# A change to a kernel

A Trainium2 kernel in raw Bass. Each change is traced through the code before it is run; then its result is given, and at the end why.

## The inputs

From the reference program:

~~~python
kernel_name = 'mk_dlrm_tower_d1_rec_r8_6635b7'
~~~

The reference program's inputs, by name, type and shape:

~~~text
r_dense_x: float32 [2048, 128]
ids: int32 [2048, 26]
tbl_0: float32 [125000, 128]
tbl_1: float32 [1000, 128]
tbl_2: float32 [12500, 128]
tbl_3: float32 [12500, 128]
tbl_4: float32 [12500, 128]
tbl_5: float32 [1000, 128]
tbl_6: float32 [12500, 128]
tbl_7: float32 [1250, 128]
tbl_8: float32 [1000, 128]
tbl_9: float32 [12500, 128]
tbl_10: float32 [1250, 128]
tbl_11: float32 [1250, 128]
tbl_12: float32 [1000, 128]
tbl_13: float32 [1000, 128]
tbl_14: float32 [1000, 128]
tbl_15: float32 [1250, 128]
tbl_16: float32 [12500, 128]
tbl_17: float32 [12500, 128]
tbl_18: float32 [12500, 128]
tbl_19: float32 [1250, 128]
tbl_20: float32 [1250, 128]
tbl_21: float32 [1000, 128]
tbl_22: float32 [1250, 128]
tbl_23: float32 [1250, 128]
tbl_24: float32 [1000, 128]
tbl_25: float32 [1000, 128]
W_top1: float32 [479, 512]
b_top1: float32 [512]
W_top2: float32 [512, 256]
b_top2: float32 [256]
W_top3: float32 [256, 1]
~~~

## The kernel

This version passes the check below. Lines that stand in the diff are not repeated here, as marked.

~~~python
from contextlib import ExitStack
import numpy as np
import concourse.bass as bass
from concourse import mybir
P = 128
B = 2048
D = 128
NF = 27
DENSE = 26
QUAD = 32
# ... lines 11 to 17 stand in the diff
COLUMN_OF = GATHERED + [DENSE] + ONEHOT
NG = len(GATHERED)
NO = len(ONEHOT)
# ... lines 21 to 34 stand in the diff
PITCH = NF + HALF
# ... lines 36 to 41 stand in the diff
ALU = mybir.AluOpType
ACT = mybir.ActivationFunctionType
def pair_order():
    return [(g, (g + k) % NF) for g in range(NF) for k in range(1, HALF + 1)]
def top1_row_order():
    first = {}
    for i in range(NF):
        for j in range(i + 1, NF):
            first[(i, j)] = len(first)
    rows = []
    for a, b in pair_order():
# ... lines 53 to 59 stand in the diff
        def psum(name, shape):
            return ctx.enter_context(nc.psum_tensor(name, shape, F32))
# ... lines 62 to 103 stand in the diff
        transposed = sem("transposed")
# ... lines 105 to 110 stand in the diff
        z1_turned = sem("z1_turned")
        z2_wrapped = sem("z2_wrapped")
        pairs_ready = sem("pairs_ready")
# ... lines 114 to 141 stand in the diff
                body(2 * i + 1, 1, False)
                body(2 * i + 2, 0, False)
            body(PAIRS - 1, (PAIRS - 1) % 2, True)
# ... lines 145 to 167 stand in the diff
            with nc.allow_non_contiguous_dma(reason="small vectors, one element per partition"):
# ... lines 169 to 192 stand in the diff
                                    pattern=[[-1, P]], channel_multiplier=1).then_inc(ident_ready, 1)
            def pair(p, par, last):
# ... lines 195 to 504 stand in the diff
        "b1": inputs["b_top1"],
        "w2": inputs["W_top2"],
        "b2": inputs["b_top2"],
        "w3": inputs["W_top3"],
    }
    for f in range(26):
        laid[f"tbl_{f}"] = inputs[f"tbl_{f}"]
    arrays, aps = {}, {}
    for name, a in laid.items():
        a = np.ascontiguousarray(a)
        arrays["in_" + name] = a
        aps[name] = nc.dram_tensor("in_" + name, a.shape, mybir.dt.from_np(a.dtype), kind="ExternalInput").ap()
    out = nc.dram_tensor("out_y", (B, 1), F32, kind="ExternalOutput").ap()
    tables = [aps.pop(f"tbl_{f}") for f in range(26)]
    build(nc, out=out, tables=tables, **aps)
    r = run(nc, [arrays], core_ids=[0])
    return r.results[0]["out_y"]
~~~

## The check

Each version is built for the chip and then run in the instruction-level simulator with its race detector on. The run must end, and the outputs must be finite and agree with the reference within bounds. A version can fail by a data race, a semaphore race, a deadlock, NaN or inf, wrong values, a read of memory that it has not written, or a refusal by the build. The simulator fills memory that was never written with NaN and refuses most reads of bytes that still belong to an earlier tile.

## Change 1, to the kernel above

~~~diff
--- before.py
+++ after.py
@@ -11,7 +11,7 @@
 SPG = P // QUAD
 GROUPS = P // SPG
 TILES = B // P
-PAIRS = B // (2 * P)
+PAIRS = TILES // 2
 S2 = 2 * P
 ONEHOT = [1, 5, 8, 12, 13, 14]
 GATHERED = [f for f in range(26) if f not in ONEHOT]
@@ -21,14 +21,11 @@
 OH_ROWS = 1000
 OH_K = 8
 OH_P = OH_ROWS // OH_K
-OH_FILLS = NO // 2
-RING = 2 * OH_K
 TCH = 4
-T_FILLS = (NG + 1 + TCH - 1) // TCH
-FRONT = 2 * T_FILLS + OH_FILLS
-GCHUNKS = 4
-CG = GROUPS // GCHUNKS
-BACK = 6
+TF = (NG + TCH - 1) // TCH
+GC = 4
+CG = GROUPS // GC
+BK = 4
 NPAIR = NF * (NF - 1) // 2
 HALF = (NF - 1) // 2
 TOP = NF - HALF
@@ -36,6 +33,7 @@
 ZK = 3
 ZP = NPAIR // ZK
 H1, H2 = 512, 256
+M1, M2 = H1 // P, H2 // P
 F32 = mybir.dt.float32
 F32R = mybir.dt.float32r
 I32 = mybir.dt.int32
@@ -53,7 +51,19 @@
         i, j = sorted((COLUMN_OF[a], COLUMN_OF[b]))
         rows.append(first[(i, j)])
     return rows + list(range(NPAIR, NPAIR + D))
-def build(nc, dense, ids, ids_t, w1, b1, w2, b2, w3, out, tables):
+def tile_steps(u, first, last):
+    tabs = [] if last else list(range(NO))[u * ((NO + 1) // 2):(u + 1) * ((NO + 1) // 2)]
+    o = [[("O", m)] for m in tabs] + [[]] * 4
+    mlp = not (first and u == 0)
+    z, l1, l2, l3 = ([("Z", 0)], [("L", 1)], [("L", 2)], [("L", 3)]) if mlp else ([], [], [], [])
+    t = [[("T", c)] for c in range(TF)]
+    g = [[("G", c)] for c in range(GC)]
+    if last and u == 1:
+        order = [t[0], t[1], z, t[2], l1, t[3], l2, l3] + t[4:] + g
+    else:
+        order = [t[0], t[1], o[0], t[2], t[3], o[1], z] + t[4:] + [l1, o[2], l2, o[3], g[0], g[1], l3, g[2], g[3]]
+    return [step for part in order for step in part]
+def build(nc, dense_t, ids, ids_t, w1, b1, w2, b2, w3, out, tables):
     with ExitStack() as ctx:
         def sb(name, shape, dt=F32):
             return ctx.enter_context(nc.sbuf_tensor(name, shape, dt))
@@ -62,42 +72,43 @@
         def sem(name):
             return ctx.enter_context(nc.semaphore(name))
         ct = sb("ct", [P, 4, GROUPS, SPG, QUAD])
-        gat = sb("gat", [P, 2, NG + 1, D])
+        gat = sb("gat", [P, 2, NG, D])
         idx = sb("idx", [P, 2, 26], I32)
         idb = sb("idb", [P, NO, S2], I32)
         tab_hi = sb("tab_hi", [P, NO, OH_K, D], F32R)
         tab_lo = sb("tab_lo", [P, NO, OH_K, D], F32R)
-        ring = sb("ring", [P, RING, S2], F32R)
+        ring = sb("ring", [P, 2, OH_K, S2], F32R)
         rowid_i = sb("rowid_i", [P, OH_K], I32)
         rowid = sb("rowid", [P, OH_K])
         ident = sb("ident", [P, P])
         z1 = sb("z1", [P, GROUPS, NF])
         z2 = sb("z2", [P, NF, PITCH])
-        zc = sb("zc", [P, 2, NPAIR])
-        zt = sb("zt", [P, 2, ZK, S2])
-        dt = sb("dt", [P, 2, S2])
+        zc = sb("zc", [P, NPAIR])
+        zt = sb("zt", [P, ZK, P])
+        dt = sb("dt", [P, 4, P])
         w1z = sb("w1z", [P, ZK, H1])
         w1d = sb("w1d", [P, H1])
-        w2s = sb("w2s", [P, H1 // P, H2])
-        w3s = sb("w3s", [P, H2 // P])
-        b1s = sb("b1s", [P, H1 // P])
-        b2s = sb("b2s", [P, H2 // P])
-        h1 = sb("h1", [P, H1 // P, S2])
-        h2 = sb("h2", [P, H2 // P, S2])
-        yrow = sb("yrow", [1, 2, S2])
-        front = psum("front", [P, 2, 512])
+        w2s = sb("w2s", [P, M1, H2])
+        w3s = sb("w3s", [P, M2])
+        b1s = sb("b1s", [P, M1])
+        b2s = sb("b2s", [P, M2])
+        h1 = sb("h1", [P, M1, P])
+        h2 = sb("h2", [P, M2, P])
+        yrow = sb("yrow", [1, P])
+        front = psum("front", [P, 2, TCH, P])
+        prod = psum("prod", [P, 2, S2])
         gram = psum("gram", [P, 2, CG, P])
-        back = psum("back", [P, 2, 512])
+        back = psum("back", [P, 512])
         ids_in = [sem(f"ids_in{i}") for i in range(2)]
-        dense_in = [sem(f"dense_in{i}") for i in range(2)]
-        gathered = [sem(f"gathered{i}") for i in range(2)]
-        idb_in = [sem(f"idb_in{i}") for i in range(OH_FILLS)]
-        table_in = [sem(f"table_in{i}") for i in range(NO)]
+        dense_in = [sem(f"dense_in{i}") for i in range(4)]
+        gathered = [[sem(f"gathered{i}_{c}") for c in range(TF)] for i in range(2)]
+        idb_in = [sem(f"idb_in{m}") for m in range(NO)]
+        table_in = [sem(f"table_in{m}") for m in range(NO)]
         weights_in = sem("weights_in")
-        rowid_ready = sem("rowid_ready")
+        rowid_made = sem("rowid_made")
         ident_zeroed = sem("ident_zeroed")
         ident_ready = sem("ident_ready")
-        const_cast = sem("const_cast")
+        rowid_ready = sem("rowid_ready")
         pads_ready = sem("pads_ready")
         hi_ready = sem("hi_ready")
         lo_ready = sem("lo_ready")
@@ -105,6 +116,7 @@
         front_free = sem("front_free")
         built = sem("built")
         used = sem("used")
+        prod_free = sem("prod_free")
         gram_done = sem("gram_done")
         gram_act = sem("gram_act")
         gram_dve = sem("gram_dve")
@@ -114,28 +126,17 @@
         back_done = sem("back_done")
         back_free = sem("back_free")
         y_out = sem("y_out")
-        def front_index(p, k):
-            return OH_FILLS + FRONT * p + k
-        def back_index(p, k):
-            return 1 + BACK * (p - 1) + k
-        def front_bank(par, k):
-            return front_index(par, k) % 2
-        def back_bank(k):
-            return (1 + k) % 2
-        def raw_table(o):
+        def static(p, at_most):
+            return isinstance(p, int) and p <= at_most
+        def fill_columns(c):
+            return range(c * TCH, min((c + 1) * TCH, NG))
+        def front_bank(par, u, c):
+            return (TF * (2 * par + u) + c) % 2
+        def prod_half(par, m):
+            return (NO * par + m) % 2
+        def raw_table(m):
             flat = ct[:, 2:4, :, :, :].rearrange("p s g j f -> p (s g j f)")
-            return flat[0:OH_P, o * OH_K * D:(o + 1) * OH_K * D]
-        def front_fills(last_pair):
-            order = []
-            for u in range(2):
-                order += [("T", u, c) for c in range(T_FILLS)]
-            if last_pair:
-                return order
-            half = T_FILLS // 2
-            at = [half, T_FILLS, 2 * T_FILLS]
-            for n, a in enumerate(at[:OH_FILLS]):
-                order.insert(a + n, ("O", None, n))
-            return order
+            return flat[0:OH_P, m * OH_K * D:(m + 1) * OH_K * D]
         def run_pairs(eng, body):
             body(0, 0, False)
             with eng.Fori(0, (PAIRS - 2) // 2) as i:
@@ -145,23 +146,22 @@
         block = ctx.enter_context(nc.Block())
         @block.sync
         def _(sp):
-            def load_ids(t, slot):
-                sp.dma_start(idx[:, slot, :], ids[bass.ds(t * P, P), :]).then_inc(ids_in[slot], 16)
+            def load_ids(t, u):
+                sp.dma_start(idx[:, u, :], ids[bass.ds(t * P, P), :]).then_inc(ids_in[u], 16)
             def load_dense(t, slot):
-                sp.dma_start(gat[:, slot, NG, :], dense[bass.ds(t * P, P), :]).then_inc(dense_in[slot], 16)
-            def load_idb(p, n):
-                src = ids_t[2 * n:2 * n + 2, bass.ds(p * S2, S2)].unsqueeze(0).to_broadcast([P, 2, S2])
-                sp.dma_start(idb[:, 2 * n:2 * n + 2, :], src).then_inc(idb_in[n], 16)
-            for t in range(2):
-                load_ids(t, t)
-            load_idb(0, 0)
-            for o in range(NO):
-                sp.dma_start(raw_table(o), tables[ONEHOT[o]].rearrange("(p k) d -> p (k d)", k=OH_K)
-                             ).then_inc(table_in[o], 16)
-            for n in range(1, OH_FILLS):
-                load_idb(0, n)
-            for t in range(2):
-                load_dense(t, t)
+                sp.dma_start(dt[:, slot, :], dense_t[:, bass.ds(t * P, P)]).then_inc(dense_in[slot], 16)
+            def load_idb(p, m):
+                src = ids_t[m:m + 1, bass.ds(p * S2, S2)].unsqueeze(0).to_broadcast([P, 1, S2])
+                sp.dma_start(idb[:, m:m + 1, :], src).then_inc(idb_in[m], 16)
+            load_ids(0, 0)
+            for m in range(NO):
+                load_idb(0, m)
+                sp.dma_start(raw_table(m), tables[ONEHOT[m]].rearrange("(p k) d -> p (k d)", k=OH_K)
+                             ).then_inc(table_in[m], 16)
+                if m == 0:
+                    load_ids(1, 1)
+                    load_dense(0, 0)
+                    load_dense(1, 1)
             sp.dma_start(w1z[0:ZP, :, :], w1[0:NPAIR, :].rearrange("(k p) n -> p k n", p=ZP)).then_inc(weights_in, 16)
             sp.dma_start(w1d[:, :], w1[NPAIR:NPAIR + D, :]).then_inc(weights_in, 16)
             sp.dma_start(w2s[:, :, :], w2.rearrange("(k p) n -> p k n", p=P)).then_inc(weights_in, 16)
@@ -169,24 +169,21 @@
                 sp.dma_start(w3s[:, :], w3.rearrange("(k p) n -> p (k n)", p=P)).then_inc(weights_in, 16)
                 sp.dma_start(b1s[:, :], b1.rearrange("(k p) -> p k", p=P)).then_inc(weights_in, 16)
                 sp.dma_start(b2s[:, :], b2.rearrange("(k p) -> p k", p=P)).then_inc(weights_in, 16)
-            def next_idb(p, n):
-                sp.wait_ge(built, RING * (OH_FILLS * p + n + 1))
-                load_idb(p + 1, n)
             def pair(p, par, last):
                 for u in range(2):
                     t = 2 * p + u
-                    if not (isinstance(p, int) and p == 0):
-                        sp.wait_ge(gathered[u], 16 * NG * p)
+                    if not static(p, 0):
+                        sp.wait_ge(transposed, TF * (t - 1))
                         load_ids(t, u)
-                        sp.wait_ge(transposed, T_FILLS * (t - 1))
-                        load_dense(t, u)
-                    if not last:
-                        for n in ((0, 1) if u == 0 else range(2, OH_FILLS)):
-                            next_idb(p, n)
+                        load_dense(t, 2 * par + u)
+                    for kind, m in tile_steps(u, False, last):
+                        if kind == "O":
+                            sp.wait_ge(built, OH_K * (NO * p + m + 1))
+                            load_idb(p + 1, m)
             run_pairs(sp, pair)
         @block.gpsimd
         def _(pool):
-            nc.gpsimd.iota(rowid_i[:, :], pattern=[[1, OH_K]], base=0, channel_multiplier=OH_K).then_inc(rowid_ready, 1)
+            nc.gpsimd.iota(rowid_i[:, :], pattern=[[1, OH_K]], base=0, channel_multiplier=OH_K).then_inc(rowid_made, 1)
             nc.gpsimd.memset(ident[:, :], 0.0).then_inc(ident_zeroed, 1)
             pool.wait_ge(ident_zeroed, 1)
             nc.gpsimd.affine_select(out=ident[:, :], in_=ident[:, :], compare_op=ALU.not_equal, fill=1.0, base=0,
@@ -195,310 +192,243 @@
                 for u in range(2):
                     t = 2 * p + u
                     pool.wait_ge(ids_in[u], 16 * (p + 1))
-                    for i, f in enumerate(GATHERED):
-                        if i % TCH == 0 and not (isinstance(p, int) and p == 0):
-                            pool.wait_ge(transposed, T_FILLS * (t - 2) + i // TCH + 1)
-                        nc.gpsimd.indirect_dma_start(
-                            out=gat[:, u, i, :], out_offset=None, in_=tables[f][:, :],
-                            in_offset=bass.IndirectOffsetOnAxis(ap=idx[:, u, f:f + 1], axis=0),
-                        ).then_inc(gathered[u], 16)
+                    pool.nop(nofuse=True)
+                    for c in range(TF):
+                        if not static(p, 0):
+                            pool.wait_ge(transposed, TF * (t - 2) + c + 1)
+                            pool.nop(nofuse=True)
+                        for i in fill_columns(c):
+                            f = GATHERED[i]
+                            nc.gpsimd.indirect_dma_start(
+                                out=gat[:, u, i, :], out_offset=None, in_=tables[f][:, :],
+                                in_offset=bass.IndirectOffsetOnAxis(ap=idx[:, u, f:f + 1], axis=0),
+                            ).then_inc(gathered[u][c], 16)
             run_pairs(pool, pair)
         @block.tensor
         def _(pe):
-            def front_wait(p, k):
-                pe.wait_ge(front_free, front_index(p, k) - 1)
-            def transpose_fill(p, par, k, u, c):
-                front_wait(p, k)
-                bank = front_bank(par, k)
-                cols = range(c * TCH, min((c + 1) * TCH, NG + 1))
+            def transpose_fill(p, par, u, c):
+                t = 2 * p + u
+                pe.wait_ge(gathered[u][c], 16 * len(fill_columns(c)) * (p + 1))
+                if not (static(p, 0) and TF * t + c < 2):
+                    pe.wait_ge(front_free, TF * t + c - 1)
+                for n, col in enumerate(fill_columns(c)):
+                    ins = nc.tensor.transpose(front[:, front_bank(par, u, c), n, :], gat[:, u, col, :], ident[:, :])
+                ins.then_inc(transposed, 1)
+            def onehot_products(p, par, m):
+                n = NO * p + m
+                half = prod_half(par, m)
+                if not (static(p, 0) and m < 2):
+                    pe.wait_ge(prod_free, n - 1)
+                for k in range(OH_K):
+                    pe.wait_ge(built, OH_K * n + k + 1)
+                    nc.tensor.matmul(prod[:, half, :], tab_hi[0:OH_P, m, k, :], ring[0:OH_P, half, k, :],
+                                     start=(k == 0), stop=False)
+                    nc.tensor.matmul(prod[:, half, :], tab_lo[0:OH_P, m, k, :], ring[0:OH_P, half, k, :],
+                                     start=False, stop=(k == OH_K - 1)).then_inc(used, 1)
+            def gram_chunk(p, par, u, c):
+                t = 2 * p + u
+                n = GC * t + c
                 if c == 0:
-                    pe.wait_ge(gathered[u], 16 * NG * (p + 1))
-                if NG in cols:
-                    pe.wait_ge(dense_in[u], 16 * (p + 1))
-                for n, col in enumerate(cols):
-                    ins = nc.tensor.transpose(front[:, bank, n * P:(n + 1) * P], gat[:, u, col, :], ident[:, :])
-                ins.then_inc(transposed, 1)
-            def onehot_fill(p, n, bank):
-                for a in range(2):
-                    for k in range(OH_K):
-                        m = a * OH_K + k
-                        pe.wait_ge(built, RING * (OH_FILLS * p + n) + m + 1)
-                        dst = front[:, bank, a * S2:(a + 1) * S2]
-                        nc.tensor.matmul(dst, tab_hi[0:OH_P, 2 * n + a, k, :], ring[0:OH_P, m, :],
-                                         start=(k == 0), stop=False)
-                        ins = nc.tensor.matmul(dst, tab_lo[0:OH_P, 2 * n + a, k, :], ring[0:OH_P, m, :],
-                                               start=False, stop=(k == OH_K - 1))
-                        ins.then_inc(used, 1)
-            def gram_tile(p, par, u, last):
+                    pe.wait_ge(front_free, TF * (t + 1))
+                if not (static(p, 0) and u == 0 and c < 2):
+                    pe.wait_ge(gram_act, n - 1)
+                    pe.wait_ge(gram_dve, n - 1)
+                for i in range(CG):
+                    four = ct[:, 2 * par + u, c * CG + i, :, :]
+                    ins = nc.tensor.matmul(gram[:, c % 2, i, 0:SPG * NF].rearrange("p (j f) -> p j f", j=SPG),
+                                           four.rearrange("p j f -> p (j f)"), four[:, :, 0:NF], start=True, stop=True)
+                ins.then_inc(gram_done, 1)
+            def transpose_pairs(t):
+                pe.wait_ge(pairs_ready, t + 1)
+                if not static(t, 0):
+                    pe.wait_ge(back_free, BK * t)
+                for k in range(ZK):
+                    ins = nc.tensor.transpose(back[0:ZP, k * P:(k + 1) * P], zc[:, k * ZP:(k + 1) * ZP], ident[:, :])
+                ins.then_inc(back_done, 1)
+            def layer(t, n, slot):
+                if n == 1 and static(t, 0):
+                    pe.wait_ge(weights_in, 16 * 6)
+                pe.wait_ge(back_free, BK * t + n)
+                if n == 1:
+                    for m in range(M1):
+                        dst, units = back[:, m * P:(m + 1) * P], slice(m * P, (m + 1) * P)
+                        nc.tensor.matmul(dst, w1d[:, units], dt[:, slot, :], start=True, stop=False)
+                        for k in range(ZK):
+                            ins = nc.tensor.matmul(dst, w1z[0:ZP, k, units], zt[0:ZP, k, :],
+                                                   start=False, stop=(k == ZK - 1))
+                elif n == 2:
+                    for m in range(M2):
+                        for k in range(M1):
+                            ins = nc.tensor.matmul(back[:, m * P:(m + 1) * P], w2s[:, k, m * P:(m + 1) * P], h1[:, k, :],
+                                                   start=(k == 0), stop=(k == M1 - 1))
+                else:
+                    for k in range(M2):
+                        ins = nc.tensor.matmul(back[0:1, 0:P], w3s[:, k:k + 1], h2[:, k, :],
+                                               start=(k == 0), stop=(k == M2 - 1))
+                ins.then_inc(back_done, 1)
+            for m in range(NO):
+                pe.wait_ge(hi_ready, m + 1)
+                pe.wait_ge(lo_ready, m + 1)
+                onehot_products(0, 0, m)
+            pe.wait_ge(ident_ready, 1)
+            pe.wait_ge(pads_ready, 2)
+            def pair(p, par, last):
+                for u in range(2):
+                    t = 2 * p + u
+                    for kind, n in tile_steps(u, static(p, 0), last):
+                        if kind == "T":
+                            transpose_fill(p, par, u, n)
+                        elif kind == "O":
+                            onehot_products(p + 1, 1 - par, n)
+                        elif kind == "G":
+                            gram_chunk(p, par, u, n)
+                        elif kind == "Z":
+                            transpose_pairs(t - 1)
+                        else:
+                            layer(t - 1, n, (2 * par + u - 1) % 4)
+            run_pairs(pe, pair)
+            transpose_pairs(TILES - 1)
+            for n in (1, 2, 3):
+                layer(TILES - 1, n, (TILES - 1) % 4)
+        @block.scalar
+        def _(act):
+            for m in range(NO):
+                act.wait_ge(table_in[m], 16)
+                nc.scalar.copy(tab_hi[0:OH_P, m, :, :].rearrange("p k d -> p (k d)"), raw_table(m)).then_inc(hi_ready, 1)
+            def copy_products(p, par, m):
+                act.wait_ge(used, OH_K * (NO * p + m + 1))
+                src = prod[:, prod_half(par, m), :].rearrange("p (s j g) -> p s j g", s=2, j=SPG)
+                dst = ct[:, 2 * par:2 * par + 2, :, :, NG + 1 + m].rearrange("p s g j -> p s j g")
+                nc.scalar.copy(dst, src).then_inc(prod_free, 1)
+            def copy_fill(p, par, u, c):
                 t = 2 * p + u
                 slot = 2 * par + u
-                pe.wait_ge(front_free, front_index(p, front_fills(last).index(("T", u, T_FILLS - 1))) + 1)
-                for c in range(GCHUNKS):
-                    n = GCHUNKS * t + c
-                    if not (isinstance(p, int) and GCHUNKS * (2 * p + u) + c < 2):
-                        pe.wait_ge(gram_act, n - 1)
-                        pe.wait_ge(gram_dve, n - 1)
-                    for i in range(CG):
-                        g = c * CG + i
-                        ins = nc.tensor.matmul(
-                            gram[:, c % 2, i, 0:SPG * (NF)].rearrange("p (j f) -> p j f", j=SPG),
-                            ct[:, slot, g, :, :].rearrange("p j f -> p (j f)"),
-                            ct[:, slot, g, :, 0:NF], start=True, stop=True)
-                    ins.then_inc(gram_done, 1)
-            def back_wait(p, k):
-                pe.wait_ge(back_free, back_index(p, k) - 1)
-            def pair_transposes(t, tpar, index, bank, first=False):
-                pe.wait_ge(pairs_ready, t + 1)
-                if not first:
-                    pe.wait_ge(back_free, index)
-                for k in range(ZK):
-                    ins = nc.tensor.transpose(back[0:ZP, bank, k * P:(k + 1) * P],
-                                              zc[:, tpar, k * ZP:(k + 1) * ZP], ident[:, :])
-                ins.then_inc(back_done, 1)
-            def layer1(p, q):
-                for half in range(2):
-                    back_wait(p, 1 + half)
-                    if half == 0:
-                        pe.wait_ge(back_free, back_index(p, 0) + 1)
-                    for n in range(2):
-                        m = 2 * half + n
-                        dst = back[:, back_bank(1 + half), n * S2:(n + 1) * S2]
-                        for k in range(ZK):
-                            nc.tensor.matmul(dst, w1z[0:ZP, k, m * P:(m + 1) * P], zt[0:ZP, q, k, :],
-                                             start=(k == 0), stop=False)
-                        ins = nc.tensor.matmul(dst, w1d[:, m * P:(m + 1) * P], dt[:, q, :], start=False, stop=True)
-                    ins.then_inc(back_done, 1)
-            def layer2(p):
-                pe.wait_ge(back_free, back_index(p, 2) + 1)
-                for n in range(H2 // P):
-                    dst = back[:, back_bank(3), n * S2:(n + 1) * S2]
-                    for k in range(H1 // P):
-                        ins = nc.tensor.matmul(dst, w2s[:, k, n * P:(n + 1) * P], h1[:, k, :],
-                                               start=(k == 0), stop=(k == H1 // P - 1))
-                ins.then_inc(back_done, 1)
-            def layer3(p):
-                pe.wait_ge(back_free, back_index(p, 3) + 1)
-                for k in range(H2 // P):
-                    ins = nc.tensor.matmul(back[0:1, back_bank(4), 0:S2], w3s[:, k:k + 1], h2[:, k, :],
-                                           start=(k == 0), stop=(k == H2 // P - 1))
-                ins.then_inc(back_done, 1)
-            pe.wait_ge(hi_ready, NO)
-            pe.wait_ge(lo_ready, NO)
-            for n in range(OH_FILLS):
-                if n >= 2:
-                    pe.wait_ge(front_free, n - 1)
-                onehot_fill(0, n, n % 2)
-            pe.wait_ge(ident_ready, 1)
+                act.wait_ge(transposed, TF * t + c + 1)
+                if c == 0:
+                    act.wait_ge(dense_in[slot], (16 * (p // 2 + 1)) if isinstance(p, int) else 8 * (p + (2 - par)))
+                    nc.scalar.copy(ct[:, slot, :, :, NG].rearrange("p g j -> p j g"),
+                                   dt[:, slot, :].rearrange("p (j g) -> p j g", j=SPG))
+                cols = fill_columns(c)
+                src = front[:, front_bank(par, u, c), 0:len(cols), :].rearrange("p f (j g) -> p f j g", j=SPG)
+                nc.scalar.copy(ct[:, slot, :, :, cols.start:cols.stop].rearrange("p g j f -> p f j g"), src
+                               ).then_inc(front_free, 1)
+            def copy_gram(p, u, c):
+                t = 2 * p + u
+                act.wait_ge(gram_done, GC * t + c + 1)
+                if c == 0 and not (static(p, 0) and u == 0):
+                    act.wait_ge(z1_turned, t)
+                for j in (0, 1):
+                    ins = nc.scalar.copy(z1[QUAD * j:QUAD * (j + 1), c * CG:(c + 1) * CG, :],
+                                         gram[QUAD * j:QUAD * (j + 1), c % 2, :, NF * j:NF * (j + 1)])
+                ins.then_inc(gram_act, 1)
+            def copy_pairs(t):
+                act.wait_ge(back_done, BK * t + 1)
+                nc.scalar.copy(zt[0:ZP, :, :].rearrange("p k s -> p (k s)"), back[0:ZP, 0:ZK * P]).then_inc(back_free, 1)
+            def finish_layer(t, n):
+                act.wait_ge(back_done, BK * t + n + 1)
+                if n < 3:
+                    h, bias, blocks = ((h1, b1s, M1), (h2, b2s, M2))[n - 1]
+                    for m in range(blocks):
+                        ins = nc.scalar.activation(h[:, m, :], back[:, m * P:(m + 1) * P], ACT.Relu, bias=bias[:, m:m + 1])
+                    ins.then_inc(back_free, 1)
+                else:
+                    if not static(t, 0):
+                        act.wait_ge(y_out, 16 * t)
+                    nc.scalar.copy(yrow[0:1, :], back[0:1, 0:P]).then_inc(back_free, 1)
+                    act.wait_ge(back_free, BK * (t + 1))
+                    act.dma_start(out[bass.ds(t * P, P), :].rearrange("s a -> a s"), yrow[0:1, :]).then_inc(y_out, 16)
+            act.wait_ge(pads_ready, 1)
+            for m in range(NO):
+                copy_products(0, 0, m)
+            act.wait_ge(pads_ready, 2)
+            act.wait_ge(weights_in, 16 * 6)
             def pair(p, par, last):
-                first = isinstance(p, int) and p == 0
-                fills = list(enumerate(front_fills(last)))
-                half = T_FILLS // 2
-                def fill_until(kind, u, c):
-                    while fills:
-                        k, (kd, fu, fc) = fills.pop(0)
-                        if kd == "T":
-                            transpose_fill(p, par, k, fu, fc)
+                for u in range(2):
+                    t = 2 * p + u
+                    for kind, n in tile_steps(u, static(p, 0), last):
+                        if kind == "T":
+                            copy_fill(p, par, u, n)
+                        elif kind == "O":
+                            copy_products(p + 1, 1 - par, n)
+                        elif kind == "G":
+                            copy_gram(p, u, n)
+                        elif kind == "Z":
+                            copy_pairs(t - 1)
                         else:
-                            front_wait(p, k)
-                            onehot_fill(p + 1, fc, front_bank(par, k))
-                        if (kd, fu, fc) == (kind, u, c):
-                            return
-                fill_until("T", 0, T_FILLS - 1)
-                if not last:
-                    fill_until("O", None, 1)
-                if first:
-                    pe.wait_ge(pads_ready, 2)
-                gram_tile(p, par, 0, last)
-                if not first:
-                    pair_transposes(2 * p - 1, 1, back_index(p, 0), back_bank(0))
-                fill_until("T", 1, half - 1)
-                if not first:
-                    pe.wait_ge(weights_in, 16 * 6)
-                    layer1(p, 1 - par)
-                fill_until("T", 1, T_FILLS - 1)
-                if not first:
-                    layer2(p)
-                if not last:
-                    fill_until("O", None, OH_FILLS - 1)
-                if not first:
-                    layer3(p)
-                gram_tile(p, par, 1, last)
-                pair_transposes(2 * p, 0, back_index(p, 5), back_bank(5), first)
-            run_pairs(pe, pair)
-            pair_transposes(TILES - 1, 1, back_index(PAIRS, 0), back_bank(0))
-            layer1(PAIRS, (PAIRS - 1) % 2)
-            layer2(PAIRS)
-            layer3(PAIRS)
-        @block.scalar
-        def _(act):
-            for o in range(NO):
-                act.wait_ge(table_in[o], 16)
-                nc.scalar.copy(tab_hi[0:OH_P, o, :, :].rearrange("p k d -> p (k d)"), raw_table(o)).then_inc(hi_ready, 1)
-            def onehot_copy(p, n, bank, s0):
-                act.wait_ge(used, RING * (OH_FILLS * p + n + 1))
-                for a in range(2):
-                    src = front[:, bank, a * S2:(a + 1) * S2].rearrange("p (s j g) -> p s j g", s=2, j=SPG)
-                    dst = ct[:, s0:s0 + 2, :, :, NG + 1 + 2 * n + a].rearrange("p s g j -> p s j g")
-                    ins = nc.scalar.copy(dst, src)
-                ins.then_inc(front_free, 1)
-            def transpose_copy(p, par, k, u, c):
-                bank = front_bank(par, k)
-                slot = 2 * par + u
-                c0, c1 = c * TCH, min((c + 1) * TCH, NG + 1)
-                act.wait_ge(transposed, T_FILLS * (2 * p + u) + c + 1)
-                src = front[:, bank, 0:(c1 - c0) * P].rearrange("p (f j g) -> p f j g", j=SPG, g=GROUPS)
-                ins = nc.scalar.copy(ct[:, slot, :, :, c0:c1].rearrange("p g j f -> p f j g"), src)
-                if c1 == NG + 1:
-                    ins = nc.scalar.copy(dt[:, par, u * P:(u + 1) * P], front[:, bank, (NG - c0) * P:(NG - c0 + 1) * P])
-                ins.then_inc(front_free, 1)
-            def gram_copy(p, u):
-                t = 2 * p + u
-                for c in range(GCHUNKS):
-                    act.wait_ge(gram_done, GCHUNKS * t + c + 1)
-                    if c == 0 and not (isinstance(p, int) and p == 0 and u == 0):
-                        act.wait_ge(z1_turned, t)
-                    for j in (0, 1):
-                        ins = nc.scalar.copy(z1[QUAD * j:QUAD * (j + 1), c * CG:(c + 1) * CG, :],
-                                             gram[QUAD * j:QUAD * (j + 1), c % 2, :, NF * j:NF * (j + 1)])
-                    ins.then_inc(gram_act, 1)
-            def zt_copy(index, bank, q, u):
-                act.wait_ge(back_done, index + 1)
-                nc.scalar.copy(zt[0:ZP, q, :, u * P:(u + 1) * P],
-                               back[0:ZP, bank, 0:ZK * P].rearrange("p (k s) -> p k s", k=ZK)).then_inc(back_free, 1)
-            def hidden_copy(p, k, h, m, bias):
-                act.wait_ge(back_done, back_index(p, k) + 1)
-                for n in range(2):
-                    ins = nc.scalar.activation(h[:, m + n, :], back[:, back_bank(k), n * S2:(n + 1) * S2], ACT.Relu,
-                                               bias=bias[:, m + n:m + n + 1])
-                ins.then_inc(back_free, 1)
-            def y_store(p):
-                act.wait_ge(back_done, back_index(p, 4) + 1)
-                nc.scalar.copy(yrow[0:1, 0, :], back[0:1, back_bank(4), 0:S2]).then_inc(back_free, 1)
-                act.wait_ge(back_free, back_index(p, 4) + 1)
-                act.dma_start(out[bass.ds((p - 1) * S2, S2), :].rearrange("s a -> a s"), yrow[0:1, 0, :]
-                              ).then_inc(y_out, 16)
-            for n in range(OH_FILLS):
-                if n == 0:
-                    act.wait_ge(pads_ready, 1)
-                onehot_copy(0, n, n % 2, 0)
-            def pair(p, par, last):
-                first = isinstance(p, int) and p == 0
-                fills = list(enumerate(front_fills(last)))
-                half = T_FILLS // 2
-                if first:
-                    act.wait_ge(pads_ready, 2)
-                def copy_until(kind, u, c):
-                    while fills:
-                        k, (kd, fu, fc) = fills.pop(0)
-                        if kd == "T":
-                            transpose_copy(p, par, k, fu, fc)
-                        else:
-                            onehot_copy(p + 1, fc, front_bank(par, k), 2 * (1 - par))
-                        if (kd, fu, fc) == (kind, u, c):
-                            return
-                copy_until("T", 0, T_FILLS - 1)
-                if not last:
-                    copy_until("O", None, 1)
-                gram_copy(p, 0)
-                if not first:
-                    zt_copy(back_index(p, 0), back_bank(0), 1 - par, 1)
-                copy_until("T", 1, half - 1)
-                if not first:
-                    act.wait_ge(weights_in, 16 * 6)
-                    hidden_copy(p, 1, h1, 0, b1s)
-                    hidden_copy(p, 2, h1, 2, b1s)
-                copy_until("T", 1, T_FILLS - 1)
-                if not first:
-                    hidden_copy(p, 3, h2, 0, b2s)
-                if not last:
-                    copy_until("O", None, OH_FILLS - 1)
-                if not first:
-                    y_store(p)
-                gram_copy(p, 1)
-                if not first:
-                    act.wait_ge(y_out, 16 * p)
-                zt_copy(back_index(p, 5), back_bank(5), par, 0)
+                            finish_layer(t - 1, n)
             run_pairs(act, pair)
-            zt_copy(back_index(PAIRS, 0), back_bank(0), (PAIRS - 1) % 2, 1)
-            hidden_copy(PAIRS, 1, h1, 0, b1s)
-            hidden_copy(PAIRS, 2, h1, 2, b1s)
-            hidden_copy(PAIRS, 3, h2, 0, b2s)
-            y_store(PAIRS)
-            act.wait_ge(y_out, 16 * PAIRS)
+            copy_pairs(TILES - 1)
+            for n in (1, 2, 3):
+                finish_layer(TILES - 1, n)
+            act.wait_ge(y_out, 16 * TILES)
         @block.vector
         def _(dve):
+            dve.wait_ge(rowid_made, 1)
+            nc.vector.tensor_copy(rowid[:, :], rowid_i[:, :]).then_inc(rowid_ready, 1)
+            nc.vector.memset(ct[:, 0:2, :, :, NF:QUAD], 0.0).then_inc(pads_ready, 1)
             dve.wait_ge(rowid_ready, 1)
-            nc.vector.tensor_copy(rowid[:, :], rowid_i[:, :]).then_inc(const_cast, 1)
-            nc.vector.memset(ct[:, 0:2, :, :, NF:QUAD], 0.0).then_inc(pads_ready, 1)
-            for o in range(NO):
-                dve.wait_ge(hi_ready, o + 1)
-                nc.vector.tensor_sub(tab_lo[0:OH_P, o, :, :].rearrange("p k d -> p (k d)"), raw_table(o),
-                                     tab_hi[0:OH_P, o, :, :].rearrange("p k d -> p (k d)")).then_inc(lo_ready, 1)
-            dve.wait_ge(lo_ready, NO)
-            nc.vector.memset(ct[:, 2:4, :, :, NF:QUAD], 0.0).then_inc(pads_ready, 1)
-            dve.wait_ge(const_cast, 1)
-            def build_onehots(p, n):
-                dve.wait_ge(idb_in[n], 16 * (p + 1))
-                for a in range(2):
-                    for k in range(OH_K):
-                        if not (isinstance(p, int) and p == 0 and n == 0):
-                            dve.wait_ge(used, RING * (OH_FILLS * p + n - 1) + a * OH_K + k + 1)
-                        nc.vector.tensor_scalar(ring[0:OH_P, a * OH_K + k, :], idb[0:OH_P, 2 * n + a, :],
-                                                rowid[0:OH_P, k:k + 1], None, ALU.is_equal).then_inc(built, 1)
-            def gram_copy(p, u):
+            def build_onehots(p, par, m):
+                n = NO * p + m
+                dve.wait_ge(idb_in[m], 16 * (p + 1))
+                for k in range(OH_K):
+                    if not (static(p, 0) and m < 2):
+                        dve.wait_ge(used, OH_K * (n - 2) + k + 1)
+                    nc.vector.tensor_scalar(ring[0:OH_P, prod_half(par, m), k, :], idb[0:OH_P, m, :],
+                                            rowid[0:OH_P, k:k + 1], None, ALU.is_equal).then_inc(built, 1)
+            def copy_gram(p, u, c):
                 t = 2 * p + u
-                for c in range(GCHUNKS):
-                    dve.wait_ge(gram_done, GCHUNKS * t + c + 1)
-                    if c == 0 and not (isinstance(p, int) and p == 0 and u == 0):
-                        dve.wait_ge(z1_turned, t)
-                    for j in (2, 3):
-                        ins = nc.vector.tensor_copy(z1[QUAD * j:QUAD * (j + 1), c * CG:(c + 1) * CG, :],
-                                                    gram[QUAD * j:QUAD * (j + 1), c % 2, :, NF * j:NF * (j + 1)])
-                    ins.then_inc(gram_dve, 1)
-            def pick_pairs(p, u):
-                t = 2 * p + u
-                first = isinstance(p, int) and p == 0
-                dve.wait_ge(gram_act, GCHUNKS * (t + 1))
-                dve.wait_ge(gram_dve, GCHUNKS * (t + 1))
-                if not (first and u == 0):
+                dve.wait_ge(gram_done, GC * t + c + 1)
+                if c == 0 and not (static(p, 0) and u == 0):
+                    dve.wait_ge(z1_turned, t)
+                for j in (2, 3):
+                    ins = nc.vector.tensor_copy(z1[QUAD * j:QUAD * (j + 1), c * CG:(c + 1) * CG, :],
+                                                gram[QUAD * j:QUAD * (j + 1), c % 2, :, NF * j:NF * (j + 1)])
+                ins.then_inc(gram_dve, 1)
+            def pick_pairs(t):
+                dve.wait_ge(gram_act, GC * (t + 1))
+                dve.wait_ge(gram_dve, GC * (t + 1))
+                if not static(t, 0):
                     dve.wait_ge(pairs_ready, t)
                 nc.vector.transpose(z2[:, :, 0:QUAD], z1[:, :, :].rearrange("p g f -> p f g")).then_inc(z1_turned, 1)
                 dve.wait_ge(z1_turned, t + 1)
                 nc.vector.tensor_copy(z2[:, TOP:NF, NF:PITCH], z2[:, TOP:NF, 0:HALF]).then_inc(z2_wrapped, 1)
-                if not first:
-                    dve.wait_ge(back_done, BACK * (p - 1) + 1 + u)
-                flat = z2[:, :, :].rearrange("p g f -> p (g f)")
-                step = PITCH + 1
-                def window(r0, n):
-                    a = r0 * PITCH + r0 + 1
-                    return flat_windows(flat, a, n, step, HALF)
-                nc.vector.tensor_copy(zc[:, u, 0:TOP * HALF].rearrange("p (g k) -> p g k", k=HALF), window(0, TOP))
+                if not static(t, 0):
+                    dve.wait_ge(back_done, BK * (t - 1) + 1)
+                nc.vector.tensor_copy(zc[:, 0:TOP * HALF].rearrange("p (g k) -> p g k", k=HALF), windows(z2, 0, TOP))
                 dve.wait_ge(z2_wrapped, t + 1)
-                nc.vector.tensor_copy(zc[:, u, TOP * HALF:NPAIR].rearrange("p (g k) -> p g k", k=HALF),
-                                      window(TOP, HALF)).then_inc(pairs_ready, 1)
-            for n in range(OH_FILLS):
-                build_onehots(0, n)
+                nc.vector.tensor_copy(zc[:, TOP * HALF:NPAIR].rearrange("p (g k) -> p g k", k=HALF),
+                                      windows(z2, TOP, HALF)).then_inc(pairs_ready, 1)
+            for m in range(NO):
+                dve.wait_ge(hi_ready, m + 1)
+                nc.vector.tensor_sub(tab_lo[0:OH_P, m, :, :].rearrange("p k d -> p (k d)"), raw_table(m),
+                                     tab_hi[0:OH_P, m, :, :].rearrange("p k d -> p (k d)")).then_inc(lo_ready, 1)
+                build_onehots(0, 0, m)
+            dve.wait_ge(lo_ready, NO)
+            nc.vector.memset(ct[:, 2:4, :, :, NF:QUAD], 0.0).then_inc(pads_ready, 1)
             def pair(p, par, last):
-                if not last:
-                    build_onehots(p + 1, 0)
-                    build_onehots(p + 1, 1)
-                gram_copy(p, 0)
-                pick_pairs(p, 0)
-                if not last:
-                    for n in range(2, OH_FILLS):
-                        build_onehots(p + 1, n)
-                gram_copy(p, 1)
-                pick_pairs(p, 1)
+                for u in range(2):
+                    tabs = [m for kind, m in tile_steps(u, False, last) if kind == "O"]
+                    for m in tabs[:1]:
+                        build_onehots(p + 1, 1 - par, m)
+                    if not (static(p, 0) and u == 0):
+                        pick_pairs(2 * p + u - 1)
+                    for m in tabs[1:]:
+                        build_onehots(p + 1, 1 - par, m)
+                    for c in range(GC):
+                        copy_gram(p, u, c)
             run_pairs(dve, pair)
-def flat_windows(flat, start, n, step, width):
-    rows = flat[:, start:start + (n - 1) * step + width]
-    return bass.AP(tensor=rows.tensor, offset=rows.offset, ap=[list(rows.ap[0]), [step, n], [1, width]])
+            pick_pairs(TILES - 1)
+def windows(z2, row, n):
+    flat = z2[:, :, :].rearrange("p g f -> p (g f)")
+    start = row * PITCH + row + 1
+    rows = flat[:, start:start + (n - 1) * (PITCH + 1) + HALF]
+    return bass.AP(tensor=rows.tensor, offset=rows.offset, ap=[list(rows.ap[0]), [PITCH + 1, n], [1, HALF]])
 def kernel(**inputs):
     import concourse.bacc as bacc
     from concourse.bass_utils import run_bass_kernel_spmd as run
     nc = bacc.Bacc("TRN2", target_bir_lowering=False, num_devices=1)
     laid = {
-        "dense": inputs["r_dense_x"],
+        "dense_t": np.asarray(inputs["r_dense_x"]).T,
         "ids": inputs["ids"],
         "ids_t": np.ascontiguousarray(np.asarray(inputs["ids"]).T[ONEHOT]),
         "w1": np.asarray(inputs["W_top1"])[top1_row_order()],
~~~

### Trace

1. Hunks in order.
   - Constants: ring split by half, `TF`, `GC`, `BK = 4`, `M1`, `M2`.
   - `tile_steps` is new: one step order per tile for PE and ACT.
   - Buffers: `gat` loses its dense column; `dt` becomes four DMA-loaded slots; `zc`, `zt`, `h1`, `h2`, `yrow` become single.
   - PSUM: `front [P,2,TCH,P]`, new `prod [P,2,S2]`, `gram` unchanged, `back [P,512]`.
   - Semaphores: `dense_in` x4, `gathered` per fill, `idb_in` per table, new `prod_free`.
   - SP: per-table loads and `dense_t`. Pool: per-fill gathers. PE, ACT and DVE: rewritten on the new order.
   - `windows` and the `dense_t` input.

2. Numbers. NG = 20, NO = 6, TF = 5, SPG = 4, GROUPS = 32, CG = 8, TILES = 16, PAIRS = 8, ZP = 117. SBUF shrinks overall (`gat`, `zc`, `zt`, `h1`, `h2`; `ring` is the same size), so no sum is needed. PSUM per partition: front 4 KiB, prod 2 KiB, gram 8 KiB, back 2 KiB. That is 16 KiB, all eight banks, so it fits. In that order prod occupies exactly one bank, holding both halves.

3. `front` fills. Is a bank rewritten before its copy? Fill F = 5t+c waits `front_free` for F-1, so fill F-2 is copied. The bank is (5(2par+u)+c)%2, whose parity is u+c, equal to that of 5t+c. Tile 0 skips the wait for F = 0 and 1 only. Each `copy_fill` increments once. These two banks hold.

4. Gathers. `gathered[u][c]` grows by 64 per pair and the wait is for 64(p+1), the whole sum. A refill waits `transposed >= 5(t-2)+c+1`, the reader of that chunk in tile t-2. `load_ids` waits for 5(t-1), after every gather of t-2 was consumed. Nothing uncovered here.

5. Dense. Is `dt` written before it is read, and its slot free on reload? ACT waits `dense_in[slot]`: p=0 wants 16; p=2i+1, par 1, wants 8(2i+2); p=2i+2 wants 8(2i+4); p=7 wants 64. These match one load per four tiles. PE reads `dt` in layer 1 after `back_free >= 4t+1`, later in ACT's stream than that wait. Reload for t waits until tile t-2 is transposed; layer 1 of t-4 ran in tile t-3, earlier on PE. Ordered.

6. One-hot ring. Index n = 6p+m has parity m, the same as `prod_half`. DVE waits `used >= 8(n-2)+k+1`, PE waits `built >= 8n+k+1`. For p=0, m=2, k=0 DVE wants 1, given by product 0. `load_idb(p+1,m)` waits `built >= 8(6p+m+1)`. Counts agree.

7. Prologue deadlock? ACT makes all six `tab_hi` before any product copy. DVE's m=2 build needs product 0, which needs only hi 0, lo 0 and eight builds. PE's product 2 needs `prod_free >= 1`, given once ACT ends its table copies and sees `pads_ready`, raised first by DVE. It advances. `raw_table` in `ct[:, 2:4]` is overwritten only after `lo_ready` 6, and ACT waits `pads_ready` 2 before touching those slots.

8. Middle trip. For u=0 PE and ACT follow T0 T1 O0 T2 T3 O1 Z T4 L1 O2 L2 G0 G1 L3 G2 G3. DVE does O0, `pick_pairs(t-1)`, O1, O2, then grams. `pick_pairs` wants all gram copies of t-1 and `back_done >= 4(t-2)+1`, both from the previous tile. Z(t-1) wants `pairs_ready >= t`. No cycle. For p=7 there are no O steps; u=1 uses the other branch on both engines alike.

9. `back`. Four uses per tile: Z waits `back_free >= 4t`, layer n waits 4t+n, and each has one ACT increment. So PE and ACT alternate on this bank strictly. The starts of later m blocks clear bits, but the earlier groups are finished. `yrow` waits `y_out >= 16t`; the final wait is 256 for 16 stores.

10. `gram`. Chunk c uses c%2, 4 KiB, two whole banks per half. PE waits both counters for n-1. ACT reads partitions 0-63 and DVE 64-127, separate quadrants. `z1` waits `z1_turned >= t`. Clean.

11. `prod`. Can PE write one half while ACT reads the other? PE has `if not (static(p, 0) and m < 2): pe.wait_ge(prod_free, n - 1)`, so product n starts once product n-2 is copied. ACT's `copy_products` waits `used >= 8(n+1)`. Byte by byte this is right. By bank, product n writes half n%2 while the copy of n-1 may be reading the other half: two 1 KiB halves of one 2 KiB bank, on all four quadrants, since output and copy span 128 partitions. The Trainium skill's PSUM page states that a TensorE write and a ScalarE read of the same bank and quadrant at once are a collision, disjoint columns included.

12. Does anything else separate them? Prologue: products 0 and 1 can both be finished while ACT makes later tables. The copy of product 0 sets `prod_free` to 1; ACT goes straight to copying product 1, while PE's product 2 is released by that 1, needing only `built >= 17`, lo 2 and hi 2. DVE can build those from `used` 1 on. Nothing delays product 2 until `prod_free` is 2. In the steady part PE issues O1 after T3, whose wait is `front_free >= 5t+2`: fills 0 and 1. ACT's copy of O0 comes after fill 1, so O0's copy and the matmuls of O1 are unordered there too.

13. Does the first matmul's clearing harm data? `start` for half 1 clears bits in the whole bank, but half 0's sum is already complete on PE. Values are not altered by this.

14. Remaining operands: `windows` computes the same strides as the old helper; `dense_t` is contiguous [128, 2048]; `ids_t[m:m+1]` broadcasts to the slot it fills; every name passed to `build` exists.

15. Weighing. Counts, slots and progress close. The fault that remains is the shared `prod` bank, with a wait distance of two products that leaves a PE write and an ACT read of that bank unordered from the prologue on. The doubt is whether disjoint columns of one bank are reported. The forecast is a PSUM bank conflict.

Verdict before the run: it fails with a data race (chance of passing: 27 in 100).

### Result

The version failed with a data race.

~~~text
PsumBankConflict: PSUM bank conflict (core 0): Activation READ(prod) and the earlier PE WRITE(prod) both use PSUM bank 2, partitions 0-31, and nothing orders them: the earlier instruction is PE instruction #32 and engine Activation is only synchronized with PE instructions through #16.
Prior Instruction I-991 :  PE Matmult out=[dt.float32@prod_set+256:[[512, 128], [1, 256]]] in=[dt.float32r@ring_set+3840:[[4096, 125], [1, 256]], dt.float32r@tab_lo_set+1920:[[6144, 125], [1, 128]]] start_tensor_calc=False stop_tensor_calc=True tile_size=(128, 128) tile_position=(0, 0)  update:S[used]++1
Current Instruction I-2777 : ACT TensorCopy wait:S[used]>=8 out=[dt.float32@ct_set+21:[[16384, 128], [4096, 2], [32, 4], [128, 32]]] in=[dt.float32@prod_set:[[512, 128], [1, 256]]]  update:S[prod_free]++1
~~~

## Trying a fix

Steps 11 and 12 found it. PE #32 ends product 1 (`prod+256`); Activation copies product 0 from `prod`, synchronized only through #16 by `used>=8`. Both halves share bank 2. All eight banks are taken, so product n must wait for copy n-1: `prod_free >= n`.

~~~diff
--- before.py
+++ after.py
@@ -218,6 +218,6 @@
                 n = NO * p + m
                 half = prod_half(par, m)
-                if not (static(p, 0) and m < 2):
-                    pe.wait_ge(prod_free, n - 1)
+                if not (static(p, 0) and m < 1):
+                    pe.wait_ge(prod_free, n)
                 for k in range(OH_K):
                     pe.wait_ge(built, OH_K * n + k + 1)
~~~

PE now starts product n only after ACT has copied product n-1, and ACT already waits for product n before copying it, so accesses to the bank alternate. The risk is a deadlock: each copy waited for stands earlier in ACT's order, and in the prologue ACT's table copies wait only for DMAs, so progress holds. `front`, `gram` and `back` look ordered. A second fault hidden behind this first message remains possible. Chance of passing: 84 in 100.

The patched version passed the check.

The run confirms that `prod_free >= n` orders the bank and that the build and simulation still end without deadlock; the patched version was not run on a chip. The patch cures the fault. It gives up the overlap of product n with the copy of product n-1, so the second half of `prod` no longer buys overlap. Halves in separate banks would keep it, but another buffer would have to release a bank.

## Why change 1 failed

The deciding rule comes from the Trainium skill's PSUM page: a TensorE write and a ScalarE read of one bank × quadrant at the same time collide, even at disjoint columns. The old kernel put both one-hot halves of a fill in one `front` bank and copied them only after all 16 `used` increments. Its next fill used the other bank.

On a chip, real overlap raises `PSUM_COLLISION` and can return wrong data; not run.

The trace in hindsight. The forecast was right. Step 11 decided it: "product n writes half n%2 while the copy of n-1 may be reading the other half". The message names the first instance, product 1 against the copy of product 0. Step 12 argued product 2 against the copy of product 1 and O1 against O0's copy, later pairs of the same kind that the message does not show. The result settles the doubt of step 15: disjoint columns of one bank are reported. The patched version passed with only the wait distance of step 11 changed.

To carry over. When a PSUM tile is split into alternating halves, compute bytes per half: halves smaller than 2 KiB can share a bank, and then a wait two uses back does not order one engine's access to one half with another engine's access to the other. Such accesses, reads included, must be ordered wherever both touch the same 32-partition quadrant of the bank.
